# A change to a kernel

A Trainium2 kernel in Tile for eight cores. Each change is traced through the code before it is run; then its result is given, and at the end why.

## The inputs

From the reference program:

~~~python
kernel_name = 'mk_metaformer_d2_conv_nhwc1024_r4_0cff22'
~~~

The reference program's inputs, by name, type and shape, before any split over the cores:

~~~text
x: bfloat16 [4, 24, 16, 256]
L0_conv_W_qkv: bfloat16 [256, 768]
L0_conv_W_proj: bfloat16 [256, 256]
L0_conv_b_proj: bfloat16 [256]
L0_ffn_gate_w: bfloat16 [256, 8]
L0_ffn_gate_b: bfloat16 [8]
L0_ffn_w1: bfloat16 [8, 256, 1024]
L0_ffn_b1: bfloat16 [8, 1024]
L0_ffn_w2: bfloat16 [8, 1024, 256]
L0_ffn_b2: bfloat16 [8, 256]
L1_conv_W_qkv: bfloat16 [256, 768]
L1_conv_W_proj: bfloat16 [256, 256]
L1_conv_b_proj: bfloat16 [256]
L1_ffn_router_w: bfloat16 [256, 8]
L1_ffn_W1: bfloat16 [8, 256, 1344]
L1_ffn_b1: bfloat16 [8, 1344]
L1_ffn_W2: bfloat16 [8, 672, 256]
L1_ffn_b2: bfloat16 [8, 256]
~~~

## The kernel

This version passes the check below. Lines that stand in the diff are not repeated here, as marked.

~~~python
import concourse.bass as bass
import concourse.tile as tile
from concourse import mybir
from concourse.masks import make_identity
BF = mybir.dt.bfloat16
F32 = mybir.dt.float32
U32 = mybir.dt.uint32
ALU = mybir.AluOpType
# ... lines 9 to 23 stand in the diff
    from contextlib import ExitStack
# ... lines 25 to 76 stand in the diff
        V.memset(epst[eps][:], eps)
# ... lines 78 to 343 stand in the diff
~~~

## The check

Each version is built for the chip and then run in the instruction-level simulator with its race detector on. The run must end, and the outputs must be finite and agree with the reference within bounds. A version can fail by a data race, a semaphore race, a deadlock, NaN or inf, wrong values, a read of memory that it has not written, or a refusal by the build. The simulator fills memory that was never written with NaN and refuses most reads of bytes that still belong to an earlier tile. Tile gives a tile its slot at its first write; tiles of one tag take their slots in the order in which the code first writes them, while other ready work may be reordered; a deadlock over slots is found when the kernel is built. The race detector takes semaphore waits and drains, with what follows from them, as order. Queue order serves between TensorE's matmuls and transposes, except in the row-tile case below; on another engine it does not order a compute instruction's write after an earlier compute instruction's read, whatever the distance. It also counts as data races, when nothing orders them, two engines on one PSUM bank and 32-partition quadrant, reads included; two matmuls from different row tiles of one tiling mode into one bank and quadrant; and two Pool instructions in which different Q7 cores both read or both write the same 16 partitions, the cores being counted from each operand's start partition. A wait on an engine's compute instruction covers its earlier compute instructions. Most reads of SBUF or PSUM bytes last written under another tensor's name are refused, padding included.

## Change 1, to the kernel above

~~~diff
--- before.py
+++ after.py
@@ -9,15 +9,10 @@
 ACT = mybir.ActivationFunctionType
 AX = mybir.AxisListType
 GROUP = [list(range(8))]
+SL = 2
+NQ = 2
 def input_shard_spec():
-    bat = ("core_a", "core_b")
-    ex3 = ("hbm", None, None)
-    ex2 = ("hbm", None)
-    return {
-        "x": (bat, None, None, None),
-        "L0_ffn_w1": ex3, "L0_ffn_b1": ex2, "L0_ffn_w2": ex3, "L0_ffn_b2": ex2,
-        "L1_ffn_W1": ex3, "L1_ffn_b1": ex2, "L1_ffn_W2": ex3, "L1_ffn_b2": ex2,
-    }
+    return {"x": (("core_a", "core_b"), None, None, None)}
 def kernel(tc, ins, outs):
     nc = tc.nc
     out = outs[0]
@@ -25,52 +20,53 @@
     with ExitStack() as st:
         const = st.enter_context(tc.sbuf_pool(name="const", bufs=1))
         work = st.enter_context(tc.sbuf_pool(name="work", bufs=2))
+        one = st.enter_context(tc.sbuf_pool(name="one", bufs=1))
         ps = st.enter_context(tc.psum_pool(name="ps", bufs=2))
-        ps1 = st.enter_context(tc.psum_pool(name="ps1", bufs=1))
-        _body(tc, nc, ins, out, const, work, ps, ps1)
-def _body(tc, nc, ins, out, const, work, ps, ps1):
+        psh = st.enter_context(tc.psum_pool(name="psh", bufs=3))
+        psy = st.enter_context(tc.psum_pool(name="psy", bufs=1))
+        _body(tc, nc, ins, out, const, work, one, ps, psh, psy)
+def _body(tc, nc, ins, out, const, work, one, ps, psh, psy):
     V, S, G, T = nc.vector, nc.scalar, nc.gpsimd, nc.tensor
+    NT = SL * 96
     x_sb = const.tile([128, 4, 256], BF, name="x_sb")
     V.memset(x_sb[:], 0.0)
     for j in range(4):
-        nc.sync.dma_start(
-            out=x_sb[32 * j:32 * j + 24],
-            in_=ins["x"][0, :, 4 * j:4 * j + 4, :],
-        )
-    par = const.tile([1, 4], F32, name="par")
-    wqkv, wproj, bp = [], [], []
+        (nc.sync, nc.scalar)[j % 2].dma_start(out=x_sb[32 * j:32 * j + 24], in_=ins["x"][0, :, 4 * j:4 * j + 4, :])
+    wqkv = [const.tile([128, 2, 768], BF, name=f"wqkv{L}") for L in range(2)]
+    wproj = [const.tile([128, 2, 256], BF, name=f"wproj{L}") for L in range(2)]
+    def load_attn(L, e1, e2):
+        e1.dma_start(out=wqkv[L][:], in_=ins[f"L{L}_conv_W_qkv"].rearrange("(k p) f -> p k f", p=128))
+        e2.dma_start(out=wproj[L][:], in_=ins[f"L{L}_conv_W_proj"].rearrange("(k p) f -> p k f", p=128))
+    load_attn(0, nc.sync, nc.scalar)
+    bp, gw, b1n, b2 = [], [], [], []
+    gb = const.tile([1, 8], BF, name="gb")
+    b1n = [const.tile([64, 128], BF, name="b1n0"), const.tile([96, 112], BF, name="b1n1")]
     for L in range(2):
-        t = const.tile([128, 2, 768], BF, name=f"wqkv{L}")
-        nc.scalar.dma_start(out=t[:], in_=ins[f"L{L}_conv_W_qkv"].rearrange("(k p) f -> p k f", p=128))
-        wqkv.append(t)
-        t = const.tile([128, 2, 256], BF, name=f"wproj{L}")
-        nc.scalar.dma_start(out=t[:], in_=ins[f"L{L}_conv_W_proj"].rearrange("(k p) f -> p k f", p=128))
-        wproj.append(t)
+        t = const.tile([128, 256], BF, name=f"b2_{L}")
+        G.memset(t[:], 0.0)
+        b2.append(t)
+    for L in range(2):
+        t = const.tile([128, 2, 8], BF, name=f"gw{L}")
+        G.dma_start(out=t[:], in_=ins[("L0_ffn_gate_w", "L1_ffn_router_w")[L]].rearrange("(k p) e -> p k e", p=128))
+        gw.append(t)
         t = const.tile([1, 256], BF, name=f"bp{L}")
-        nc.scalar.dma_start(out=t[:], in_=ins[f"L{L}_conv_b_proj"].rearrange("(o f) -> o f", o=1))
+        G.dma_start(out=t[:], in_=ins[f"L{L}_conv_b_proj"].rearrange("(o f) -> o f", o=1))
         bp.append(t)
-    gw = []
-    for L, nm in ((0, "L0_ffn_gate_w"), (1, "L1_ffn_router_w")):
-        t = const.tile([128, 2, 8], BF, name=f"gw{L}")
-        nc.scalar.dma_start(out=t[:], in_=ins[nm].rearrange("(k p) e -> p k e", p=128))
-        gw.append(t)
-    gb = const.tile([1, 8], BF, name="gb")
-    nc.scalar.dma_start(out=gb[:], in_=ins["L0_ffn_gate_b"].rearrange("(o f) -> o f", o=1))
-    b1n = [const.tile([32, 128], BF, name="b1n0"), const.tile([48, 112], BF, name="b1n1")]
-    nc.scalar.dma_start(out=b1n[0][:], in_=ins["L0_ffn_b1"].rearrange("e (k p) -> (e k) p", p=128))
-    nc.scalar.dma_start(out=b1n[1][:], in_=ins["L1_ffn_b1"].rearrange("e (k p) -> (e k) p", p=112))
-    b2 = []
-    for L in range(2):
-        t = const.tile([1, 4, 256], BF, name=f"b2_{L}")
-        nc.scalar.dma_start(out=t[:], in_=ins[f"L{L}_ffn_b2"].rearrange("(o e) f -> o e f", o=1))
-        b2.append(t)
-    w1 = [const.tile([128, 4, 2, 1024], BF, name="w1_0"), const.tile([128, 4, 2, 1344], BF, name="w1_1")]
-    w2 = [const.tile([128, 4, 8, 256], BF, name="w2_0"), const.tile([112, 4, 6, 256], BF, name="w2_1")]
-    for L in range(2):
+        if L == 0:
+            G.dma_start(out=gb[:], in_=ins["L0_ffn_gate_b"].rearrange("(o f) -> o f", o=1))
+        G.dma_start(out=b1n[L][:], in_=ins[f"L{L}_ffn_b1"].rearrange("e (k p) -> (e k) p", p=(128, 112)[L]))
+        G.dma_start(out=b2[L][0:8, :], in_=ins[f"L{L}_ffn_b2"][:, :])
+    w1 = [const.tile([128, 8, 2, 1024], BF, name="w1_0"), const.tile([128, 8, 2, 1344], BF, name="w1_1")]
+    w2 = [const.tile([128, 8, 8, 256], BF, name="w2_0"), const.tile([112, 8, 6, 256], BF, name="w2_1")]
+    def load_experts(L, groups):
         n1, n2 = (("L0_ffn_w1", "L0_ffn_w2"), ("L1_ffn_W1", "L1_ffn_W2"))[L]
-        for e in range(4):
-            nc.sync.dma_start(out=w1[L][:, e], in_=ins[n1][e].rearrange("(k p) f -> p k f", p=128))
-            nc.sync.dma_start(out=w2[L][:, e], in_=ins[n2][e].rearrange("(k p) f -> p k f", p=(128, 112)[L]))
+        for a, b in groups:
+            nc.sync.dma_start(out=w1[L][:, a:b], in_=ins[n1][a:b].rearrange("e (k p) f -> p e k f", p=128))
+            nc.sync.dma_start(out=w2[L][:, a:b], in_=ins[n2][a:b].rearrange("e (k p) f -> p e k f", p=(128, 112)[L]))
+    load_experts(0, [(0, 1), (1, 2), (2, 4), (4, 6), (6, 8)])
+    load_attn(1, nc.sync, nc.sync)
+    load_experts(1, [(0, 2), (2, 4), (4, 6), (6, 8)])
+    S.preload_act_table_set("natural_log_exp_and_others")
     epst = {}
     for eps in (1e-6, 1e-5):
         epst[eps] = const.tile([128, 1], F32, name="eps%d" % (eps * 1e6))
@@ -78,266 +74,338 @@
     ident = const.tile([128, 128], BF, name="ident")
     make_identity(nc, ident[:])
     ones1 = const.tile([1, 128], BF, name="ones1")
-    G.memset(ones1[:], 1.0)
-    pool_m = const.tile([128, 4, 32], BF, name="pool_m")
-    G.memset(pool_m[:], 0.0)
-    for dj in range(-3, 4):
-        G.affine_select(out=pool_m[:, :, 0:24], in_=pool_m[:, :, 0:24], compare_op=ALU.not_equal, fill=1.0,
-                        base=-32 * dj, pattern=[[-32, 4], [-1, 24]], channel_multiplier=1)
+    V.memset(ones1[:], 1.0)
+    pool_m = const.tile([128, 32], BF, name="pool_m")
+    with nc.allow_low_precision("0/1 matrix"):
+        V.tensor_reduce(out=pool_m[:], in_=ident[:].rearrange("p (j n) -> p n j", j=4), axis=AX.X, op=ALU.add)
     iop = const.tile([128, 4], F32, name="iop")
     G.iota(iop[:], pattern=[[-16, 4]], base=0, channel_multiplier=1, allow_small_or_imprecise_dtypes=True)
     qm1 = const.tile([128, 4], F32, name="qm1")
     qm2 = const.tile([128, 4], F32, name="qm2")
     qmask = const.tile([128, 4], F32, name="qmask")
     sc = 1.0 / (16.0 * 16.0 * 4.0)
-    V.tensor_scalar(out=qm1[:], in0=iop[:], scalar1=-7.5, scalar2=None, op0=ALU.add)
-    V.tensor_tensor(out=qm1[:], in0=qm1[:], in1=qm1[:], op=ALU.mult)
-    V.tensor_scalar(out=qm1[:], in0=qm1[:], scalar1=64.0, scalar2=sc, op0=ALU.is_lt, op1=ALU.mult)
-    V.tensor_scalar(out=qm2[:], in0=iop[:], scalar1=-71.5, scalar2=None, op0=ALU.add)
-    V.tensor_tensor(out=qm2[:], in0=qm2[:], in1=qm2[:], op=ALU.mult)
-    V.tensor_scalar(out=qm2[:], in0=qm2[:], scalar1=64.0, scalar2=sc, op0=ALU.is_lt, op1=ALU.mult)
+    for t, c0 in ((qm1, 7.5), (qm2, 71.5)):
+        V.tensor_scalar(out=t[:], in0=iop[:], scalar1=-c0, scalar2=None, op0=ALU.add)
+        V.tensor_tensor(out=t[:], in0=t[:], in1=t[:], op=ALU.mult)
+        V.tensor_scalar(out=t[:], in0=t[:], scalar1=64.0, scalar2=sc, op0=ALU.is_lt, op1=ALU.mult)
     V.tensor_tensor(out=qmask[:], in0=qm1[:], in1=qm2[:], op=ALU.add)
     kmask = const.tile([128, 2], F32, name="kmask")
     V.tensor_scalar(out=kmask[:, 1:2], in0=iop[:, 0:1], scalar1=63.5, scalar2=None, op0=ALU.is_gt)
     V.tensor_scalar(out=kmask[:, 0:1], in0=iop[:, 0:1], scalar1=63.5, scalar2=None, op0=ALU.is_lt)
     iota8 = const.tile([128, 8], F32, name="iota8")
     G.iota(iota8[:], pattern=[[1, 8]], base=0, channel_multiplier=0, allow_small_or_imprecise_dtypes=True)
+    A = const.tile([128, 4, 4, 32], BF, name="A")
+    G.memset(A[:], 0.0)
     BD = const.tile([128, 16, 128], BF, name="BD")
     G.memset(BD[:], 0.0)
-    A = const.tile([128, 4, 4, 32], BF, name="A")
-    G.memset(A[:], 0.0)
-    b1 = []
-    for L in range(2):
-        p, n = ((128, 32), (112, 48))[L]
-        pt = ps1.tile([128, 4, 8], F32, tag="misc", name=f"b1ps{L}").bitcast(BF) if False else ps1.tile([128, 64], BF, tag="misc", name=f"b1ps{L}")
+    comb_p = const.tile([96, SL, 128], BF, name="comb_p")
+    G.memset(comb_p[:], 0.0)
+    yTp = const.tile([128, 2, SL, 4, 32], BF, name="yTp")
+    G.memset(yTp[:], 0.0)
+    sel = const.tile([128, 8, 128], BF, name="sel")
+    G.tensor_copy(sel[:], ident[:, 0:8].unsqueeze(2).to_broadcast([128, 8, 128]))
+    vpid = nc.vector.partition_id()
+    own = (vpid % NQ) * SL
+    b1 = [None, None]
+    def load_b1(L):
+        p, n = ((128, 64), (112, 96))[L]
+        pt = ps.tile([128, 96], BF, tag="tp", name=f"b1ps{L}")
         T.transpose(pt[0:p, 0:n], b1n[L][:], ident[0:n, 0:n])
-        t = const.tile([128, 48], F32, name=f"b1_{L}")
+        t = const.tile([128, 96], F32, name=f"b1_{L}")
         V.tensor_copy(t[0:p, 0:n], pt[0:p, 0:n])
-        b1.append(t)
-    hbm = nc.partition_id() % 2
-    def layernorm(xin, eps, tag, hi, lo=None):
+        b1[L] = t
+    def ln_stats(xin, n, eps, tag):
         stt = work.tile([128, 4, 6], F32, tag="stt", name=f"stt{tag}")
         mv = work.tile([128, 4, 2], F32, tag="mv", name=f"mv{tag}")
-        for i in range(4):
+        for i in range(n):
             V.bn_stats(out=stt[:, i, :], in_=xin[:, i, :])
-        for i in range(4):
             V.bn_aggr(out=mv[:, i, :], in_=stt[:, i, :])
         rstd = work.tile([128, 4], F32, tag="rstd", name=f"rstd{tag}")
-        S.activation(out=rstd[:], in_=mv[:, :, 1], func=ACT.Ln, bias=epst[eps][:])
-        S.activation(out=rstd[:], in_=rstd[:], func=ACT.Exp, scale=-0.5)
-        for i in range(4):
-            V.tensor_scalar(out=hi[:, i, :], in0=xin[:, i, :], scalar1=mv[:, i, 0:1], scalar2=rstd[:, i:i + 1],
-                            op0=ALU.subtract, op1=ALU.mult)
-        if lo is not None:
-            xf = work.tile([128, 4, 256], F32, tag="xf", name=f"xf{tag}")
-            for i in range(4):
-                V.tensor_scalar(out=xf[:, i, :], in0=xin[:, i, :], scalar1=mv[:, i, 0:1], scalar2=rstd[:, i:i + 1],
-                                op0=ALU.subtract, op1=ALU.mult)
-            V.tensor_tensor(out=lo[:], in0=xf[:], in1=hi[:], op=ALU.subtract)
-    def transpose_all(src, dst):
-        pt = ps.tile([128, 2, 4, 128], BF, tag="tp", name="tp")
-        for k in range(2):
-            for i in range(4):
+        S.activation(out=rstd[:, 0:n], in_=mv[:, 0:n, 1], func=ACT.Ln, bias=epst[eps][:])
+        S.activation(out=rstd[:, 0:n], in_=rstd[:, 0:n], func=ACT.Exp, scale=-0.5)
+        return mv, rstd
+    def norm(eng, o, xin, mv, rstd, i):
+        eng.tensor_scalar(out=o, in0=xin[:, i, :], scalar1=mv[:, i, 0:1], scalar2=rstd[:, i:i + 1],
+                          op0=ALU.subtract, op1=ALU.mult)
+    def transposes(src, name):
+        pt = ps.tile([128, 2, SL, 128], BF, tag="tp", name=name)
+        for k in range(2):
+            for i in range(SL):
                 T.transpose(pt[:, k, i, :], src[:, i, 128 * k:128 * k + 128], ident[:])
-        V.tensor_copy(dst[:, 0], pt[:, 0])
-        S.copy(dst[:, 1], pt[:, 1])
-    def attn(L, xin, xout):
-        xl = work.tile([128, 4, 256], BF, tag="xl", name=f"xl_a{L}")
-        layernorm(xin, 1e-6, f"a{L}", xl)
-        mps = ps.tile([128, 2, 128], F32, tag="sm", name=f"mps{L}")
-        for k in range(2):
-            for i in range(4):
-                T.matmul(mps[:, k, :], lhsT=xl[:, i, 128 * k:128 * k + 128], rhs=pool_m[:].rearrange("p a b -> p (a b)"),
-                         start=(i == 0), stop=(i == 3))
-        mT = work.tile([128, 2, 128], BF, tag="mT", name=f"mT{L}")
-        V.tensor_copy(mT[:], mps[:])
-        xT = work.tile([128, 2, 4, 128], BF, tag="xT", name=f"xTa{L}")
-        transpose_all(xl, xT)
-        qps = ps.tile([128, 2, 128], F32, tag="sm", name=f"qps{L}")
-        kps = ps.tile([128, 2, 128], F32, tag="sm", name=f"kps{L}")
+        return pt
+    def attn(L, xin, xres, xout):
+        n = 4 if L == 0 else SL
+        mv, rstd = ln_stats(xin, n, 1e-6, f"a{L}")
+        xl = one.tile([128, 4, 256], BF, tag="xl", name=f"xl_a{L}")
+        for i in range(n):
+            norm(G if (i == 3) else V, xl[:, i, :], xin, mv, rstd, i)
+        mps = ps.tile([128, 2, 32], F32, tag="sm", name=f"mps{L}")
+        for k in range(2):
+            for i in range(n):
+                T.matmul(mps[:, k, :], lhsT=xl[:, i, 128 * k:128 * k + 128], rhs=pool_m[:], start=(i == 0), stop=(i == n - 1))
+        mT = work.tile([128, 2, 32], BF, tag="mT", name=f"mT{L}")
+        if L == 0:
+            V.tensor_copy(mT[:], mps[:])
+            xlo = one.tile([128, SL, 256], BF, tag="xlo", name="xlo")
+            V.tensor_copy(xlo[:], xl[:, bass.ds(own, SL), :])
+        else:
+            mine = const.tile([128, 64], F32, name="mmine")
+            V.tensor_copy(mine[:], mps[:].rearrange("p a b -> p (a b)"))
+            theirs = const.tile([128, 64], F32, name="mtheirs")
+            _pair_send(tc, nc, theirs, mine, "mean")
+            V.tensor_tensor(out=mT[:].rearrange("p a b -> p (a b)"), in0=mine[:], in1=theirs[:], op=ALU.add)
+            xlo = xl
+        pt = transposes(xlo, f"xtp{L}")
+        xT = work.tile([128, 2, SL, 128], BF, tag="xT", name=f"xTa{L}")
+        S.copy(xT[:], pt[:])
+        qk = ps.tile([128, 2, 2, 32], F32, tag="sm", name=f"qk{L}")
         for m in range(2):
-            for k in range(2):
-                T.matmul(qps[:, m, :], lhsT=wqkv[L][:, k, 128 * m:128 * m + 128], rhs=mT[:, k, :], start=(k == 0), stop=(k == 1))
-        for m in range(2):
-            for k in range(2):
-                T.matmul(kps[:, m, 0:32], lhsT=wqkv[L][:, k, 256 + 128 * m:256 + 128 * m + 128], rhs=mT[:, k, 0:32], start=(k == 0), stop=(k == 1))
-        qm = work.tile([128, 2, 4, 32], BF, tag="qm", name=f"qm{L}")
-        V.tensor_tensor(out=qm[:], in0=qps[:].rearrange("p k (j n) -> p k j n", j=4),
+            for t in range(2):
+                for k in range(2):
+                    c0 = 256 * t + 128 * m
+                    T.matmul(qk[:, m, t, :], lhsT=wqkv[L][:, k, c0:c0 + 128], rhs=mT[:, k, :], start=(k == 0), stop=(k == 1))
+        qm = one.tile([128, 2, 4, 32], BF, tag="qm", name=f"qm{L}")
+        V.tensor_tensor(out=qm[:], in0=qk[:, :, 0, :].unsqueeze(2).to_broadcast([128, 2, 4, 32]),
                         in1=qmask[:].unsqueeze(1).unsqueeze(3).to_broadcast([128, 2, 4, 32]), op=ALU.mult)
-        kT = work.tile([128, 2, 2, 32], BF, tag="kT", name=f"kT{L}")
-        V.tensor_tensor(out=kT[:], in0=kps[:, :, 0:32].unsqueeze(2).to_broadcast([128, 2, 2, 32]),
-                        in1=kmask[:].unsqueeze(1).unsqueeze(3).to_broadcast([128, 2, 2, 32]), op=ALU.mult)
+        kT = one.tile([128, 2, 2, 32], BF, tag="kT", name=f"kT{L}")
+        for hf in range(2):
+            S.mul(kT[:, :, hf, :], qk[:, :, 1, :], kmask[:, hf:hf + 1])
         sps = ps.tile([128, 4, 32], F32, tag="sm", name=f"sps{L}")
         for k in range(2):
             T.matmul(sps[:, 2 * k:2 * k + 2, :], lhsT=qm[:, k].rearrange("p j n -> p (j n)"), rhs=kT[:, k],
                      start=True, stop=True)
+        vps = psh.tile([128, SL, 256], F32, tag="h", name=f"vps{L}")
+        for i in range(SL):
+            for k in range(2):
+                T.matmul(vps[:, i, :], lhsT=xT[:, k, i, :], rhs=wqkv[L][:, k, 512:768], start=(k == 0), stop=(k == 1))
         mx = work.tile([128, 4], F32, tag="mx", name=f"mx{L}")
         V.tensor_reduce(out=mx[:], in_=sps[:, :, 0:24], axis=AX.X, op=ALU.max)
-        sd = work.tile([128, 4, 24], F32, tag="sd", name=f"sd{L}")
+        sd = one.tile([128, 4, 24], F32, tag="sd", name=f"sd{L}")
         V.tensor_tensor(out=sd[:], in0=sps[:, :, 0:24], in1=mx[:].unsqueeze(2).to_broadcast([128, 4, 24]), op=ALU.subtract)
-        ex = work.tile([128, 4, 24], F32, tag="ex", name=f"ex{L}")
+        ex = one.tile([128, 4, 24], F32, tag="ex", name=f"ex{L}")
         S.activation(out=ex[:], in_=sd[:], func=ACT.Exp)
         sm = work.tile([128, 4], F32, tag="smx", name=f"smx{L}")
         V.tensor_reduce(out=sm[:], in_=ex[:], axis=AX.X, op=ALU.add)
         V.reciprocal(out=sm[:], in_=sm[:])
         V.tensor_tensor(out=A[:, :, :, 0:24], in0=ex[:].unsqueeze(2).to_broadcast([128, 4, 4, 24]),
                         in1=sm[:].unsqueeze(2).unsqueeze(3).to_broadcast([128, 4, 4, 24]), op=ALU.mult)
-        atp = ps.tile([128, 4, 4, 32], F32, tag="big", name=f"atp{L}")
+        vsb = one.tile([128, SL, 256], BF, tag="vsb", name=f"v{L}")
+        S.copy(vsb[:], vps[:])
+        atp = ps.tile([128, 4, 128], BF, tag="tp", name=f"atp{L}")
         for g in range(4):
-            T.matmul(atp[:, g].rearrange("p a b -> p (a b)"), lhsT=A[:, g].rearrange("p a b -> p (a b)"), rhs=ident[:], start=True, stop=True)
+            T.transpose(atp[:, g, :], A[:, g].rearrange("p a b -> p (a b)"), ident[:])
         for j in range(4):
             r = slice(32 * j, 32 * j + 32)
-            o, i_ = BD[r, :, 32 * j:32 * j + 32], atp[r].rearrange("p g h n -> p (g h) n")
+            o = BD[r, :, 32 * j:32 * j + 24]
+            i_ = atp[r].rearrange("p g (h n) -> p (g h) n", h=4)[:, :, 0:24]
             (V.tensor_copy if j % 2 == 0 else S.copy)(o, i_)
-        vsb = work.tile([128, 4, 256], BF, tag="vsb", name=f"v{L}")
+        ops = psh.tile([128, 16, SL, 16], F32, tag="h", name=f"ops{L}")
+        osb = one.tile([128, SL, 256], BF, tag="osb", name=f"osb{L}")
         for hh in range(2):
-            vps = ps.tile([128, 2, 256], F32, tag="big", name=f"vps{L}")
-            for i2 in range(2):
-                i = 2 * hh + i2
-                for k in range(2):
-                    T.matmul(vps[:, i2, :], lhsT=xT[:, k, i, :], rhs=wqkv[L][:, k, 512:768], start=(k == 0), stop=(k == 1))
-            (V.tensor_copy if hh == 0 else S.copy)(vsb[:, 2 * hh:2 * hh + 2, :], vps[:])
-        osb = work.tile([128, 4, 256], BF, tag="osb", name=f"osb{L}")
-        for hh in range(2):
-            ops = ps.tile([128, 8, 4, 16], F32, tag="big", name=f"ops{L}")
             for h8 in range(8):
                 h = 8 * hh + h8
-                T.matmul(ops[:, h8], lhsT=BD[:, h, :], rhs=vsb[:, :, 16 * h:16 * h + 16], start=True, stop=True)
+                T.matmul(ops[:, h], lhsT=BD[:, h, :], rhs=vsb[:, :, 16 * h:16 * h + 16], start=True, stop=True)
             (V.tensor_copy if hh == 0 else S.copy)(
-                osb[:, :, 128 * hh:128 * hh + 128].rearrange("p i (h d) -> p h i d", h=8), ops[:])
-        oT = work.tile([128, 2, 4, 128], BF, tag="xT", name=f"oT{L}")
-        transpose_all(osb, oT)
-        for hh in range(2):
-            pps = ps.tile([128, 2, 256], F32, tag="big", name=f"pps{L}")
-            for i2 in range(2):
-                i = 2 * hh + i2
-                for k in range(2):
-                    T.matmul(pps[:, i2, :], lhsT=oT[:, k, i, :], rhs=wproj[L][:, k, :], start=(k == 0), stop=False)
-                T.matmul(pps[:, i2, :], lhsT=ones1[:], rhs=bp[L][:], start=False, stop=True)
-            V.tensor_tensor(out=xout[:, 2 * hh:2 * hh + 2, :], in0=pps[:], in1=xin[:, 2 * hh:2 * hh + 2, :], op=ALU.add)
-    def router(L, xT, xTl):
-        lps = ps.tile([128, 4, 8], F32, tag="sm", name=f"lps{L}")
-        for i in range(4):
+                osb[:, :, 128 * hh:128 * hh + 128].rearrange("p i (h d) -> p h i d", h=8), ops[:, 8 * hh:8 * hh + 8])
+        pps = [psh.tile([128, 256], F32, tag="h", name=f"pps{L}_{i}") for i in range(SL)]
+        pt = ps.tile([128, 2, SL, 128], BF, tag="tp", name=f"otp{L}")
+        oT = work.tile([128, 2, SL, 128], BF, tag="xT", name=f"oT{L}")
+        for i in range(SL):
+            T.matmul(pps[i][:], lhsT=ones1[:], rhs=bp[L][:], start=True, stop=False)
+        for k in range(2):
+            for i in range(SL):
+                T.transpose(pt[:, k, i, :], osb[:, i, 128 * k:128 * k + 128], ident[:])
+            (V.tensor_copy if k == 0 else S.copy)(oT[:, k], pt[:, k])
+        for i in range(SL):
+            for k in range(2):
+                T.matmul(pps[i][:], lhsT=oT[:, k, i, :], rhs=wproj[L][:, k, :], start=False, stop=(k == 1))
+            V.tensor_tensor(out=xout[:, i, :], in0=pps[i][:], in1=xres(i), op=ALU.add)
+    def evac96(dst, pt):
+        for k in range(2):
+            (V.tensor_copy if k == 0 else S.copy)(
+                dst[:, k].rearrange("p i (j n) -> p i j n", j=4),
+                pt[:, k].rearrange("p i (j n) -> p i j n", j=4)[:, :, :, 0:24])
+    def pre_moe(L, x1):
+        mv, rstd = ln_stats(x1, SL, 1e-5, f"m{L}")
+        hi = one.tile([128, SL, 256], BF, tag="hi", name=f"hi{L}")
+        lo = one.tile([128, SL, 256], BF, tag="lo", name=f"lo{L}")
+        xf = one.tile([128, SL, 256], F32, tag="xf", name=f"xf{L}")
+        for i in range(SL):
+            norm(V, hi[:, i, :], x1, mv, rstd, i)
+        xT = one.tile([128, 2, SL, 96], BF, tag="xTm", name=f"xTm{L}")
+        evac96(xT, transposes(hi, f"hitp{L}"))
+        for i in range(SL):
+            norm(G, xf[:, i, :], x1, mv, rstd, i)
+        G.tensor_tensor(out=lo[:], in0=xf[:], in1=hi[:], op=ALU.subtract)
+        return xT, lo
+    def router(L, xT, lo):
+        xTl = one.tile([128, 2, SL, 96], BF, tag="xTl", name=f"xTl{L}")
+        evac96(xTl, transposes(lo, f"lotp{L}"))
+        lps = ps.tile([128, SL, 8], F32, tag="sm", name=f"lps{L}")
+        for i in range(SL):
             ops_ = [(xT, 0), (xT, 1), (xTl, 0), (xTl, 1)]
             for n, (t, k) in enumerate(ops_):
-                T.matmul(lps[:, i, :], lhsT=t[:, k, i, :], rhs=gw[L][:, k, :], start=(n == 0), stop=(n == 3 and L == 1))
+                T.matmul(lps[0:96, i, :], lhsT=t[:, k, i, :], rhs=gw[L][:, k, :], start=(n == 0), stop=(n == 3 and L == 1))
             if L == 0:
-                T.matmul(lps[:, i, :], lhsT=ones1[:], rhs=gb[:], start=False, stop=True)
-        lg = work.tile([128, 4, 8], F32, tag="lg", name=f"lg{L}")
-        V.tensor_copy(lg[:], lps[:])
-        srt = work.tile([128, 4, 8], F32, tag="srt", name=f"srt{L}")
-        idx = work.tile([128, 4, 8], U32, tag="idx", name=f"idx{L}")
-        for i in range(4):
+                T.matmul(lps[0:96, i, :], lhsT=ones1[:, 0:96], rhs=gb[:], start=False, stop=True)
+        lg = work.tile([96, SL, 8], F32, tag="lg", name=f"lg{L}")
+        V.tensor_copy(lg[:], lps[0:96])
+        srt = one.tile([96, SL, 8], F32, tag="srt", name=f"srt{L}")
+        idx = one.tile([96, SL, 8], U32, tag="idx", name=f"idx{L}")
+        for i in range(SL):
             V.max(out=srt[:, i, :], in_=lg[:, i, :])
-        for i in range(4):
+        for i in range(SL):
             V.max_index(out=idx[:, i, :], in_max=srt[:, i, :], in_values=lg[:, i, :])
         n = 8 if L == 0 else 2
-        sb = work.tile([128, 4, 8], F32, tag="sb", name=f"sb{L}")
-        V.tensor_tensor(out=sb[:], in0=srt[:], in1=srt[:, :, 0:1].to_broadcast([128, 4, 8]), op=ALU.subtract)
+        sb = one.tile([96, SL, 8], F32, tag="sb", name=f"sb{L}")
+        V.tensor_tensor(out=sb[:], in0=srt[:], in1=srt[:, :, 0:1].to_broadcast([96, SL, 8]), op=ALU.subtract)
         S.activation(out=sb[:], in_=sb[:], func=ACT.Exp)
-        den = work.tile([128, 4], F32, tag="den", name=f"den{L}")
+        idf = work.tile([96, SL, 2], F32, tag="idf", name=f"idf{L}")
+        V.tensor_copy(idf[:], idx[:, :, 0:2])
+        M = one.tile([96, SL, 2, 8], F32, tag="M", name=f"M{L}")
+        for i in range(SL):
+            V.tensor_tensor(out=M[:, i], in0=iota8[0:96].unsqueeze(1).to_broadcast([96, 2, 8]),
+                            in1=idf[:, i].unsqueeze(2).to_broadcast([96, 2, 8]), op=ALU.is_equal)
+        den = work.tile([96, SL], F32, tag="den", name=f"den{L}")
         V.tensor_reduce(out=den[:], in_=sb[:, :, 0:n], axis=AX.X, op=ALU.add)
         V.reciprocal(out=den[:], in_=den[:])
-        w = work.tile([128, 4, 2], F32, tag="w", name=f"w{L}")
-        V.tensor_tensor(out=w[:], in0=sb[:, :, 0:2], in1=den[:].unsqueeze(2).to_broadcast([128, 4, 2]), op=ALU.mult)
-        idf = work.tile([128, 4, 2], F32, tag="idf", name=f"idf{L}")
-        V.tensor_copy(idf[:], idx[:, :, 0:2])
-        M = work.tile([128, 4, 2, 8], F32, tag="M", name=f"M{L}")
-        for t in range(2):
-            V.tensor_tensor(out=M[:, :, t, :], in0=iota8[:].unsqueeze(1).to_broadcast([128, 4, 8]),
-                            in1=idf[:, :, t:t + 1].to_broadcast([128, 4, 8]), op=ALU.is_equal)
-            V.tensor_tensor(out=M[:, :, t, :], in0=M[:, :, t, :], in1=w[:, :, t:t + 1].to_broadcast([128, 4, 8]), op=ALU.mult)
-        comb = work.tile([128, 4, 8], F32, tag="comb", name=f"comb{L}")
-        V.tensor_tensor(out=comb[:], in0=M[:, :, 0, :], in1=M[:, :, 1, :], op=ALU.add)
-        cm = work.tile([128, 4, 4], F32, tag="cm", name=f"cm{L}")
-        V.tensor_copy(cm[:], comb[:, :, bass.ds(hbm * 4, 4)])
-        return cm
-    def moe(L, xin, xT, cm):
-        acc = work.tile([128, 4, 256], F32, tag="acc", name=f"acc{L}")
-        P = (128, 112)[L]
-        KF = (8, 6)[L]
+        w = work.tile([96, SL, 2], F32, tag="w", name=f"w{L}")
+        V.tensor_tensor(out=w[:], in0=sb[:, :, 0:2], in1=den[:].unsqueeze(2).to_broadcast([96, SL, 2]), op=ALU.mult)
+        for i in range(SL):
+            V.tensor_tensor(out=M[:, i], in0=M[:, i], in1=w[:, i].unsqueeze(2).to_broadcast([96, 2, 8]), op=ALU.mult)
+        V.tensor_tensor(out=comb_p[:, :, 0:8], in0=M[:, :, 0, :], in1=M[:, :, 1, :], op=ALU.add)
+        ct = ps.tile([128, SL, 96], BF, tag="tp", name=f"ct{L}")
+        for i in range(SL):
+            T.transpose(ct[:, i, :], comb_p[:, i, :], ident[0:96, 0:96])
+        combT = work.tile([128, NT], BF, tag="combT", name=f"combT{L}")
+        V.tensor_copy(combT[:], ct[:].rearrange("p a b -> p (a b)"))
+        cB = one.tile([128, 8, NT], BF, tag="cB", name=f"combB{L}")
+        for e2 in range(4):
+            cp = ps.tile([128, 2, 256], F32, tag="sm", name=f"cb{L}_{e2}")
+            for e in range(2):
+                T.matmul(cp[:, e, 0:NT], lhsT=sel[:, 2 * e2 + e, :], rhs=combT[:], start=True, stop=True)
+            V.tensor_copy(cB[:, 2 * e2:2 * e2 + 2, :], cp[:, :, 0:NT])
+        return combT, cB
+    def moe_h(L, e, xT, cB):
+        P, KF = ((128, 8), (112, 6))[L]
         xr = [xT[:, k].rearrange("p a b -> p (a b)") for k in range(2)]
-        for e in range(4):
-            act = work.tile([128, 8, 4, 128], BF, tag="act", name=f"act{L}")
+        act = work.tile([128, 8, NT], BF, tag="act", name=f"act{L}_{e}")
+        act2 = work.tile([128, 8, NT], BF, tag="act2", name=f"act2{L}_{e}")
+        sg = None
+        def mm(dst, m):
+            for k in range(2):
+                T.matmul(dst, lhsT=w1[L][:, e, k, P * m:P * m + P], rhs=xr[k], start=(k == 0), stop=(k == 1))
+        if L == 0:
+            for m2 in range(KF // 2):
+                hp = psh.tile([128, 2, 256], F32, tag="h", name=f"hp{L}")
+                for mm_ in range(2):
+                    m = 2 * m2 + mm_
+                    mm(hp[:, mm_, 0:NT], m)
+                    S.activation(out=act[:, m, :], in_=hp[:, mm_, 0:NT], func=ACT.Silu, bias=b1[L][:, e * 8 + m:e * 8 + m + 1])
+        else:
+            sg = work.tile([128, 6, NT], BF, tag="sg", name=f"sg{e}")
             for m in range(KF):
-                hp = ps.tile([128, 512], F32, tag="big", name=f"hp{L}")
-                for k in range(2):
-                    T.matmul(hp[0:P, :], lhsT=w1[L][:, e, k, P * m:P * m + P], rhs=xr[k], start=(k == 0), stop=(k == 1))
-                if L == 0:
-                    S.activation(out=act[0:P, m].rearrange("p a b -> p (a b)"), in_=hp[0:P, :], func=ACT.Silu, bias=b1[L][0:P, e * KF + m:e * KF + m + 1])
-                else:
-                    gp = ps.tile([128, 512], F32, tag="big", name=f"gp{L}")
-                    mg = KF + m
-                    for k in range(2):
-                        T.matmul(gp[0:P, :], lhsT=w1[L][:, e, k, P * mg:P * mg + P], rhs=xr[k], start=(k == 0), stop=(k == 1))
-                    sg = work.tile([128, 512], F32, tag="sg", name="sg")
-                    S.activation(out=sg[0:P, :], in_=gp[0:P, :], func=ACT.Silu, bias=b1[L][0:P, e * 12 + mg:e * 12 + mg + 1])
-                    V.scalar_tensor_tensor(out=act[0:P, m].rearrange("p a b -> p (a b)"), in0=hp[0:P, :], scalar=b1[L][0:P, e * 12 + m:e * 12 + m + 1],
-                                           in1=sg[0:P, :], op0=ALU.add, op1=ALU.mult)
-            for hh in range(2):
-                yp = ps.tile([128, 2, 256], F32, tag="big", name=f"yp{L}")
-                for i2 in range(2):
-                    i = 2 * hh + i2
-                    for m in range(KF):
-                        T.matmul(yp[:, i2, :], lhsT=act[0:P, m, i, :], rhs=w2[L][0:P, e, m, :], start=(m == 0), stop=False)
-                    T.matmul(yp[:, i2, :], lhsT=ones1[:], rhs=b2[L][:, e, :], start=False, stop=True)
-                for i2 in range(2):
-                    i = 2 * hh + i2
-                    if e == 0:
-                        V.tensor_scalar(out=acc[:, i, :], in0=yp[:, i2, :], scalar1=cm[:, i, e:e + 1], scalar2=None, op0=ALU.mult)
-                    else:
-                        V.scalar_tensor_tensor(out=acc[:, i, :], in0=yp[:, i2, :], scalar=cm[:, i, e:e + 1], in1=acc[:, i, :],
-                                               op0=ALU.mult, op1=ALU.add)
-        return acc
-    def pair_exchange(L, acc, xin, xout):
-        send = const.tile([128, 1024], BF, name=f"send{L}")
-        V.tensor_copy(send[:], acc[:].rearrange("p a b -> p (a b)"))
-        every = const.tile([128, 1024], BF, name=f"recv{L}")
-        _pair_send(tc, nc, every, send, f"pair{L}")
-        xm = work.tile([128, 4, 256], F32, tag="xm", name=f"xm{L}")
-        V.tensor_tensor(out=xm[:], in0=xin[:], in1=acc[:], op=ALU.add)
-        V.tensor_tensor(out=xout[:].rearrange("p a b -> p (a b)"), in0=xm[:].rearrange("p a b -> p (a b)"), in1=every[:], op=ALU.add)
-    xcur = x_sb
-    for L in range(2):
-        x1 = const.tile([128, 4, 256], F32, name=f"x1_{L}")
-        attn(L, xcur, x1)
-        hi = work.tile([128, 4, 256], BF, tag="xl", name=f"hi{L}")
-        lo = work.tile([128, 4, 256], BF, tag="lo", name=f"lo{L}")
-        layernorm(x1, 1e-5, f"m{L}", hi, lo)
-        xT = work.tile([128, 2, 4, 128], BF, tag="xTm", name=f"xTm{L}")
-        xTl = work.tile([128, 2, 4, 128], BF, tag="xTl", name=f"xTl{L}")
-        transpose_all(hi, xT)
-        transpose_all(lo, xTl)
-        cm = router(L, xT, xTl)
-        acc = moe(L, x1, xT, cm)
-        x2 = const.tile([128, 4, 256], F32, name=f"x2_{L}")
-        pair_exchange(L, acc, x1, x2)
-        xcur = x2
-    mine = const.tile([128, 512], BF, name="mine")
-    V.tensor_copy(mine[:].rearrange("p (a b) -> p a b", a=2), xcur[:, bass.ds(hbm * 2, 2), :])
-    every = const.tile([128, 8, 512], BF, name="every")
-    with tc.collective(replica_groups=GROUP, shared_outs=[every[:]], sems=1, stream="final") as cc:
-        (recv,) = cc.sems
-        cc.remote_dma_broadcast_einops(every[:], mine[:], remote_sem=recv, repeat="R p f -> S p R f")
-        cc.wait_inc(recv, 16, acquire=[every[:]])
+                hp = psh.tile([128, 2, 256], F32, tag="h", name=f"hp{L}")
+                mm(hp[0:P, 1, 0:NT], KF + m)
+                S.activation(out=sg[0:P, m, :], in_=hp[0:P, 1, 0:NT], func=ACT.Silu, bias=b1[L][0:P, e * 12 + KF + m:e * 12 + KF + m + 1])
+                mm(hp[0:P, 0, 0:NT], m)
+                V.scalar_tensor_tensor(out=act[0:P, m, :], in0=hp[0:P, 0, 0:NT], scalar=b1[L][0:P, e * 12 + m:e * 12 + m + 1],
+                                       in1=sg[0:P, m, :], op0=ALU.add, op1=ALU.mult)
+        hm = KF // 2
+        for q in range(2):
+            V.tensor_tensor(out=act2[0:P, hm * q:hm * q + hm, :], in0=act[0:P, hm * q:hm * q + hm, :],
+                            in1=cB[0:P, e, :].unsqueeze(1).to_broadcast([P, hm, NT]), op=ALU.mult)
+        return act2
+    def moe_y(L, e, act2, y, first, last):
+        P, KF = ((128, 8), (112, 6))[L]
+        for c in range(2):
+            for m in range(KF):
+                T.matmul(y[:, c, 0:NT], lhsT=w2[L][0:P, e, m, 128 * c:128 * c + 128], rhs=act2[0:P, m, :],
+                         start=False, stop=(last and c == 1 and m == KF - 1))
+    def moe(L, xT, lo, x1hl=None):
+        y = psy.tile([128, 2, 256], F32, tag="y", name=f"y{L}")
+        combT, cB = router(L, xT, lo)
+        for c in range(2):
+            T.matmul(y[:, c, 0:NT], lhsT=b2[L][:, 128 * c:128 * c + 128], rhs=combT[:], start=(c == 0), stop=False)
+            if x1hl is not None:
+                for t in x1hl:
+                    for i in range(SL):
+                        T.matmul(y[:, c, 96 * i:96 * i + 96], lhsT=t[:, i, 128 * c:128 * c + 128],
+                                 rhs=ident[:].rearrange("p (j n) -> p j n", j=4)[:, :, 0:24], start=False, stop=False)
+        prev = None
+        for e in range(8):
+            a = moe_h(L, e, xT, cB)
+            if prev is not None:
+                moe_y(L, e - 1, prev, y, False, False)
+            prev = a
+        moe_y(L, 7, prev, y, False, True)
+        return y
+    x1 = const.tile([128, SL, 256], F32, name="x1_0")
+    attn(0, x_sb, lambda i: x_sb[:, bass.ds(own + i, 1), :].rearrange("p o c -> p (o c)"), x1)
+    load_b1(0)
+    xT, lo = pre_moe(0, x1)
+    y = moe(0, xT, lo)
+    for k in range(2):
+        (V.tensor_copy if k == 0 else S.copy)(yTp[:, k, :, :, 0:24], y[:, k, 0:NT].rearrange("p (i j n) -> p i j n", i=SL, j=4))
+    tp = ps.tile([128, SL, 256], BF, tag="tp", name="ytp")
+    x2 = const.tile([128, SL, 256], F32, name="x2")
+    for i in range(SL):
+        for k in range(2):
+            T.transpose(tp[:, i, 128 * k:128 * k + 128], yTp[:, k, i].rearrange("p j n -> p (j n)"), ident[:])
+        V.tensor_tensor(out=x2[:, i, :], in0=tp[:, i, :], in1=x1[:, i, :], op=ALU.add)
+    S.preload_act_table_set("natural_log_exp_and_others")
+    x3 = const.tile([128, SL, 256], F32, name="x1_1")
+    attn(1, x2, lambda i: x2[:, i, :], x3)
+    load_b1(1)
+    xT, lo = pre_moe(1, x3)
+    x3h = const.tile([128, SL, 256], BF, name="x3h")
+    x3l = const.tile([128, SL, 256], BF, name="x3l")
+    G.tensor_copy(x3h[:], x3[:])
+    G.tensor_tensor(out=x3l[:], in0=x3[:], in1=x3h[:], op=ALU.subtract)
+    y = moe(1, xT, lo, (x3h, x3l))
+    yo = const.tile([128, 2, NT], BF, name="yo")
+    for k in range(2):
+        (V.tensor_copy if k == 0 else S.copy)(yo[:, k], y[:, k, 0:NT])
+    tp = ps.tile([128, SL, 256], BF, tag="tp", name="otp")
+    fin = const.tile([96, SL * 256], BF, name="fin")
+    for i in range(SL):
+        for k in range(2):
+            T.transpose(tp[0:96, i, 128 * k:128 * k + 128], yo[:, k, 96 * i:96 * i + 96], ident[:])
+        (V.tensor_copy if i == 0 else S.copy)(fin[:, 256 * i:256 * i + 256], tp[0:96, i, :])
+    every = const.tile([96, 8, SL * 256], BF, name="every")
+    _gather0(tc, nc, every, fin, "final")
     for b in range(4):
-        for h in range(2):
-            for j in range(4):
-                eng = (nc.sync, nc.scalar)[j % 2]
-                eng.dma_start(out=out[b, :, 4 * j + 2 * h:4 * j + 2 * h + 2, :],
-                              in_=every[32 * j:32 * j + 24, 2 * b + h, :].rearrange("p (i c) -> p i c", i=2))
+        eng = (nc.sync, nc.scalar)[b % 2]
+        for j in range(4):
+            eng.dma_start(out=out[b].rearrange("n (j q i) c -> j n q (i c)", j=4, q=NQ)[j],
+                          in_=every[24 * j:24 * j + 24, NQ * b:NQ * b + NQ, :])
+def _targets(arm, r2):
+    from concourse.libnrt import get_dma_mask_from_physical, logical_to_physical_core_id, PhysicalAddress
+    r = arm.logical % 8
+    peer = arm.logical - r + r2
+    phys = logical_to_physical_core_id(peer, arm.node_id_4, trn_type="TRN2")
+    pa = PhysicalAddress.from_phys(phys)
+    mask = get_dma_mask_from_physical(int(arm) % 128, phys)
+    return pa, mask
 def _pair_send(tc, nc, dst, src, stream):
-    from concourse.libnrt import get_dma_mask_from_physical, logical_to_physical_core_id, PhysicalAddress
     from concourse.kernels.custom_comms.operand import DstId, remote_transfer
     with tc.collective(replica_groups=GROUP, shared_outs=[dst[:]], sems=1, stream=stream) as cc:
         (recv,) = cc.sems
         for arm in tc.SwitchCoreId([mybir.EngineType.Pool], n=512):
-            r = arm.logical % 8
-            peer = arm.logical - r + (r ^ 1)
-            phys = logical_to_physical_core_id(peer, arm.node_id_4, trn_type="TRN2")
-            pa = PhysicalAddress.from_phys(phys)
-            mask = get_dma_mask_from_physical(int(arm) % 128, phys)
+            pa, mask = _targets(arm, (arm.logical % 8) ^ 1)
             assert bin(mask).count("1") == 16, hex(mask)
             cc.remote_dma_fused([remote_transfer(dst_ids=[DstId(rid=pa.rid, pnc=pa.pnc)], dma_engine_mask=mask,
                                                  remote_sem=recv.sem, src=src[:], dst=dst[:])])
         cc.wait_inc(recv, 16, acquire=[dst[:]])
+def _gather0(tc, nc, every, src, stream):
+    from concourse.kernels.custom_comms.operand import DstId, remote_transfer
+    with tc.collective(replica_groups=GROUP, shared_outs=[every[:]], sems=1, stream=stream) as cc:
+        (recv,) = cc.sems
+        for arm in tc.SwitchCoreId([mybir.EngineType.Pool], n=512):
+            r = arm.logical % 8
+            pa, mask = _targets(arm, 0)
+            n = bin(mask).count("1")
+            cc.remote_dma_fused([remote_transfer(dst_ids=[DstId(rid=pa.rid, pnc=pa.pnc)], dma_engine_mask=mask,
+                                                 remote_sem=recv.sem, src=src[:], dst=every[:, r, :])])
+            if r == 0:
+                cc.wait_inc(recv, 16 * 8, acquire=[every[:]])
~~~

### Trace

1. The hunks, in order.
 - Shard spec: only `x` stays sharded, so each core gets all 8 experts.
 - Pools: `one` (bufs 1), `psh` (3), `psy` (1); `ps1` goes.
 - Loads: 8-expert `w1`/`w2`, reordered queues, zeroed `b2` of 128 partitions.
 - Constants: `pool_m` of 32 columns, `comb_p`, `yTp`, `sel`, `own`.
 - Attention: Q/K on 32 pooled columns, V/O on two column groups, `_pair_send` of the layer-1 mean.
 - Router and MoE: 96 packed tokens per group, transposed `y` in one bank.
 - Tail: `_gather0` replaces the broadcast.

2. SBUF in bytes per partition, tiles padded to 32.
 - const: `w1` 32768+43008, `w2` 32768+24576, `wqkv` 6144, `wproj` 2048, `x_sb` 2048, `every` 8192, `BD` 4096, `sel` 2048, `x1`/`x2`/`x3` 6144, `x3h`/`x3l` 2048, `A` 1024, `yTp` 1024, `b2` 1024, `bp` 1024, `fin` 1024, `yo` 768, `b1` 768, `comb_p` 512, mean pair 512, `b1n` 480, `ident` and `ones1` 512, the rest 416. Sum 174976.
 - work: one set is 10368 (`act` and `act2` 3072 each, `sg` 2304, `xT` 1024, `combT` 384, small 512), doubled 20736.
 - one: 15680 (`cB` 3072, `xl` 2048, `xf` 2048, six tiles of 1024, two of 768, small 832).
 - Total 211392. The Trainium skill gives about 208 KiB usable, 212992. It fits with about 1,400 to spare.

3. PSUM: `ps` has tags `tp` and `sm`, 2 slots each; `psh` 3; `psy` 1. That is 8 banks. The largest tiles (`vps` 2*256*4, `ops` 16*2*16*4, `hp`, `cp`, `y`) are 2048 bytes each, one bank exactly.

4. Do slots deadlock? Tag `h` goes `vps`, `ops`, `pps0`, `pps1`. The fourth needs `vps`'s slot, freed by `S.copy(vsb[:], vps[:])`, which comes earlier. Tag `y`'s second tile waits for layer 0's copies to `yTp`, written before. In `one`, `hi`, `lo` and `cB` have finished in layer 0 before layer 1 writes them. No cycle.

5. The accumulation in `y`. First matmul: `start=(c == 0)` on columns 0:192 over 128 partitions, which clears the whole bank on four quadrants. At c=1 `start=False` meets clear bits at columns 256:448 and overwrites. In layer 1 the identity matmuls add onto columns 96i. `moe_y` then adds for e=0..7, and the last matmul, c=1, m=KF-1, carries the only stop. The skill says `last_mm` has no observable effect. While it is open, no other group uses this bank, so no later start clears it before the stop.

6. Other shared banks: `qk`, `lps`, `mps`, `vps` and `cp` run each group to its end before the next start, and a start clears bits, not data. `pps0` and `pps1` are open together but in separate banks. Engine readers of `hp`, `tp` and `ops` halves meet TensorE in one bank; Tile serializes such pairs.

7. Pads. `pool_m` now maps rows 24..31 too. In layer 0 `x_sb` pads are zero and normalise to 0. `BD` is zeroed and only columns 0:24 are written, so pad outputs are 0 and `x1` pads equal the projection bias, finite. `yTp` pads are zero. Key pads are left out by `[:, :, 0:24]` and by `A`'s memset. Nothing unwritten is read here.

8. Index checks. `own` is 0 or 2; `own + i` reaches 3 of 4. Head 4g+j: `sps` partitions (j, n), column g; the transpose gives partitions (a, nk), free (j, nq), matching `BD[r, :, 32*j:32*j+24]`. `sel[:, e]` broadcasts row e of `combT`; `comb_p` columns 8..127 are zero. `b1[0]` column e*8+m reaches 63, `b1[1]` reaches 95. Final DMA: column 4j+2q+i against `every[24j:24j+24, 2b+q]`, consistent with core 2b+q.

9. Operand legality. Transposes have BF in and BF out. Pool work (`norm` at i==3, `xf`, `lo`, `x3l`) stays in SBUF. `S.mul` with a [128,1] scale follows the skill's pointer scale. One matmul pairs `y[:, c, 96 * i:96 * i + 96]`, [128,96], with a rhs of [128,4,24]: element counts agree at 96, and only the shapes differ. Whether the builder compares shapes is not printed.

10. The mean exchange: `mine` is written by V from PSUM, sent to `r ^ 1`, and `wait_inc(recv, 16, acquire=...)` meets a mask asserted to have 16 engines. Each core sums two F32 partials of the same 16 columns. Closed.

11. The gather. Each core sends `fin` to core 0, slot r; core 0 waits for 16*8 = 128. If every mask has 16 engines, the count is exact, and a single threshold of the whole sum cannot be met early. The count `n` is computed but not asserted, so a narrower mask would leave core 0 waiting for ever. The printed lines do not give `get_dma_mask_from_physical` for non-partners; the partner case has 16.

12. Cores 1..7: do they read unwritten bytes? The output DMAs run on every core, and `every` is filled only on core 0. There the DMA copies initial contents, NaN, into that core's own `out`. Whether this fails depends on whether the check judges copies other than core 0's; the text does not say. The name `_gather0` and the guarded wait show a result meant to be taken from core 0.

13. Weighing: space, banks, slots, written bits and indices close. The riskiest new access is the read of `every`: on core 0 it is closed by `cc.wait_inc(recv, 16 * 8, acquire=[every[:]])`, on the others it remains open as an unwritten read. Next come the mask width and the matmul shape. None is a certain failure from the printed lines, so a pass is forecast with the non-root outputs as chief doubt.

Verdict before the run: it passes the check (chance of passing: 63 in 100).

### Result

The version read memory that it had not written, or went out of bounds.

~~~text
concourse.bass_interp.WorkerFailure: Worker process crashed during simulation: 2 (exit code 1), 3 (exit code 1), 4 (exit code 1), 5 (exit code 1), 6 (exit code 1), 7 (exit code 1), 8 (exit code 1)
Worker 2 raised RuntimeError: Attempt to read data for sbuf tensor every_2041 (id: 158) accessed memory that's uninitialized
(The other workers' errors are in this exception's `raised`, and on stderr.)
~~~

## Trying a fix

Step 12 of the trace found this. Workers 2 to 8 stopped on `every_2041`, which fits cores 1 to 7: `_gather0` fills `every` only on core 0, while all cores store it to `out`. Every core needs all 8 slots; zeroing would store wrong outputs there, so the send becomes a broadcast.

~~~diff
--- before.py
+++ after.py
@@ -368,11 +368,12 @@
         (V.tensor_copy if k == 0 else S.copy)(yo[:, k], y[:, k, 0:NT])
     tp = ps.tile([128, SL, 256], BF, tag="tp", name="otp")
-    fin = const.tile([96, SL * 256], BF, name="fin")
+    fin = const.tile([128, SL * 256], BF, name="fin")
+    V.memset(fin[96:128, :], 0.0)
     for i in range(SL):
         for k in range(2):
             T.transpose(tp[0:96, i, 128 * k:128 * k + 128], yo[:, k, 96 * i:96 * i + 96], ident[:])
-        (V.tensor_copy if i == 0 else S.copy)(fin[:, 256 * i:256 * i + 256], tp[0:96, i, :])
-    every = const.tile([96, 8, SL * 256], BF, name="every")
-    _gather0(tc, nc, every, fin, "final")
+        (V.tensor_copy if i == 0 else S.copy)(fin[0:96, 256 * i:256 * i + 256], tp[0:96, i, :])
+    every = const.tile([128, 8, SL * 256], BF, name="every")
+    _gather_all(tc, every, fin, "final")
     for b in range(4):
         eng = (nc.sync, nc.scalar)[b % 2]
@@ -398,14 +399,7 @@
                                                  remote_sem=recv.sem, src=src[:], dst=dst[:])])
         cc.wait_inc(recv, 16, acquire=[dst[:]])
-def _gather0(tc, nc, every, src, stream):
-    from concourse.kernels.custom_comms.operand import DstId, remote_transfer
+def _gather_all(tc, every, src, stream):
     with tc.collective(replica_groups=GROUP, shared_outs=[every[:]], sems=1, stream=stream) as cc:
         (recv,) = cc.sems
-        for arm in tc.SwitchCoreId([mybir.EngineType.Pool], n=512):
-            r = arm.logical % 8
-            pa, mask = _targets(arm, 0)
-            n = bin(mask).count("1")
-            cc.remote_dma_fused([remote_transfer(dst_ids=[DstId(rid=pa.rid, pnc=pa.pnc)], dma_engine_mask=mask,
-                                                 remote_sem=recv.sem, src=src[:], dst=every[:, r, :])])
-            if r == 0:
-                cc.wait_inc(recv, 16 * 8, acquire=[every[:]])
+        cc.remote_dma_broadcast_einops(every[:], src[:], remote_sem=recv, repeat="R p f -> S p R f")
+        cc.wait_inc(recv, 16, acquire=[every[:]])
~~~

The broadcast fills all 8 slots of `every` on every core: 8 senders add 2 each, meeting the count of 16 before the stores. Its shapes, [128, 512] into [128, 8, 512], are those of the passing kernel, and the memset writes rows 96 to 127 of `fin`. SBUF bytes per partition stay unchanged. The remaining risk is a fault the early stop hid: wrong values, or a race in the new compute or the mean exchange. Chance of passing: 80 in 100.

The patched version passed the check.

The run confirms that filling `every` on all cores ends the refused read, and it showed no second fault; the patched version was not run on a chip. The patch cures the fault, but gives up the gather to core 0. "Every core needs all 8 slots" holds for complete outputs everywhere; neither run shows that the check judges them all. The 128-partition shape and the memset of `fin` were not tested alone.

## Why change 1 failed

The deciding rule is the check's: a DMA store's read of SBUF memory that the version has not written fails by itself. The output loop stands outside any core test, so it reads `every` on all eight cores. A wait cannot supply the missing bytes: `cc.wait_inc` only declares a count, and although the join pads the other arms' totals, no transfer in `_gather0` writes `every` on those cores.

Before the change, `remote_dma_broadcast_einops` filled `every` on each core, and the `acquire` held that core's stores until the data had come. On a chip the read in the failing version would copy old SBUF bytes into seven outputs.

The trace in hindsight. Step 12 reached the place and then asked the wrong question: "Whether this fails depends on whether the check judges copies other than core 0's". The refusal came at the read, before any output could be judged. Step 13's "None is a certain failure from the printed lines" is therefore false, and so is the forecast of a pass; its ranking, which puts the read of `every` first, was right. Step 12 also has the DMA copying NaN; the simulator refused the read instead.

Step 11's doubt over `16 * 8` stays unproved: mask widths for targets other than the partner are not printed, and the failing run shows no hang. The patched version drops that gather and waits for the broadcast's 16, so its pass does not settle the doubt.

In step 2 the space total of 211392 recounts correctly, though only five tiles of `one` have 1024 bytes, not six; the small tiles, 1856 bytes instead of 832, make up the difference.

To carry over. When a broadcast to all cores becomes a gather to one, check every later read of the destination on the cores that no longer receive: under this check a DMA store's read of unwritten SBUF memory fails even if that core's output is never judged.
